# Per-request LoRA layer, then dense layer with top-two expert LoRA, both residual

A Trainium2 kernel in raw Bass, and a series of changes to it. Each change is traced through the code, then its result is given.

The kernel handles 4096 tokens in 32 tiles of 128, and every engine walks the tiles through `tile_loop`: seven passes over four unrolled tiles, then the last four outside the loop. The tensor engine transposes operands and multiplies into eight PSUM banks (`X`, `A` and `O` in pairs, `H` and `B`), while the scalar and vector engines split fp32 values into float32r high and low parts so that products keep their accuracy. The sync engine loads tiles and adapters and stores each half of `out_sb`; gpsimd sets constants and forms the low part of the first adapter. All order between engines comes from semaphores; inside the tile loop most of their counts grow with the tile number through `count(t, per, plus)`. The `ahead` memsets add one to each `out_ready[h]` and `out_stored[h]` before the first tile.

## The reference

~~~python
import numpy as np
import jax
import jax.numpy as jnp
def _softmax(x, axis=-1):
    return jax.nn.softmax(x, axis=axis)
def _gelu(x):
    return jax.nn.gelu(x, approximate=True)
def _silu(x):
    return jax.nn.silu(x)
def _sigmoid(x):
    return jax.nn.sigmoid(x)
def _layernorm(x, axis=-1, eps=1e-05):
    m = jnp.mean(x, axis=axis, keepdims=True)
    v = jnp.var(x, axis=axis, keepdims=True)
    return (x - m) / jnp.sqrt(v + eps)
def _scatter_add(tgt, idx, src, axis=0):
    return tgt.at[idx].add(src)
def _segment_sum(src, seg, n):
    return jax.ops.segment_sum(src, seg, n)
kernel_name = 'mk_cond_resid_d2_seqx_r4_ec8181'
def setup_inputs(seed: int=0):
    np.random.seed(seed)
    _w = jnp.asarray
    def _rec_inputs():
        import jax
        import jax.numpy as jnp
        _rk = jax.random.key(seed)
        x = -7.109e-05 + 0.9999 * jax.random.normal(jax.random.fold_in(_rk, 1), (64, 64, 1024), jnp.float32)
        _lenS = 64 - jax.random.randint(jax.random.fold_in(_rk, 7), (64,), 0, max(1, 64 // 4) + 1, jnp.int32)
        _lenS2 = 64 - jax.random.randint(jax.random.fold_in(_rk, 8), (64,), 0, max(1, 64 // 4) + 1, jnp.int32)
        itok_B_4_50 = jax.random.randint(jax.random.fold_in(_rk, 11), (64,), 4, 51, jnp.int32)
        itok_B_0_7 = jax.random.randint(jax.random.fold_in(_rk, 12), (64,), 0, 8, jnp.int32)
        return (x, itok_B_4_50, itok_B_0_7)
    x, itok_B_4_50, itok_B_0_7 = _rec_inputs()
    def _L0_cond_setup():
        import jax, jax.numpy as jnp
        import numpy as np
        RANK = 16
        ALPHA = 16.0
        SCALING = ALPHA / RANK
        key = jax.random.key(seed)
        k1, k2, k3, k4 = jax.random.split(key, 4)
        batch, n_tok, d_in, d_out, n_adapters, rank = (8, 512, 1024, 1024, 64, RANK)
        x = jax.random.normal(k1, (batch, n_tok, d_in), dtype=jnp.float32)
        A = jax.random.normal(k2, (n_adapters, d_out, rank), dtype=jnp.float32) * 0.02
        B = jax.random.normal(k3, (n_adapters, rank, d_in), dtype=jnp.float32)
        adapter_ids = jax.random.randint(k4, (batch,), 0, n_adapters, dtype=jnp.int32)
        return {'x': x, 'A': A, 'B': B, 'adapter_ids': adapter_ids}
    _L0_cond_all = _L0_cond_setup()
    _L0_cond_in = {k: v for k, v in _L0_cond_all.items() if k in ('A', 'B')}
    del _L0_cond_all
    def _L1_cond_setup():
        import jax, jax.numpy as jnp
        import numpy as np
        TOP_K = 2
        LANG_BIAS = 5.0
        SCALING = 32.0 / 16.0
        LANGUAGE_PAD_ID = -1
        key = jax.random.key(seed)
        ks = jax.random.split(key, 6)
        B, T, D, O, E, R = (4, 512, 1024, 1024, 8, 16)
        x = jax.random.normal(ks[0], (B, T, D), dtype=jnp.float32)
        language_ids = jax.random.randint(ks[1], (B,), 0, E).astype(jnp.int64)
        W = jax.random.normal(ks[2], (O, D), dtype=jnp.float32) * (1.0 / np.sqrt(D))
        Wr = jax.random.normal(ks[3], (E, D), dtype=jnp.float32) * (1.0 / np.sqrt(D))
        A = jax.random.normal(ks[4], (E, R, D), dtype=jnp.float32) * (1.0 / np.sqrt(D))
        Bm = jax.random.normal(ks[5], (O, R), dtype=jnp.float32) * 0.0
        Bm = jnp.broadcast_to(Bm, (E, O, R)) + jax.random.normal(ks[5], (E, O, R), dtype=jnp.float32) * 0.02
        return {'x': x, 'language_ids': language_ids, 'W': W, 'Wr': Wr, 'A': A, 'B': Bm}
    _L1_cond_all = _L1_cond_setup()
    _L1_cond_in = {k: v for k, v in _L1_cond_all.items() if k in ('W', 'Wr', 'A', 'B')}
    del _L1_cond_all
    return {'x': x, 'itok_B_4_50': itok_B_4_50, 'itok_B_0_7': itok_B_0_7, 'L0_cond_A': _L0_cond_in['A'], 'L0_cond_B': _L0_cond_in['B'], 'L1_cond_W': _L1_cond_in['W'], 'L1_cond_Wr': _L1_cond_in['Wr'], 'L1_cond_A': _L1_cond_in['A'], 'L1_cond_B': _L1_cond_in['B']}
def reference(x, itok_B_4_50, itok_B_0_7, L0_cond_A, L0_cond_B, L1_cond_W, L1_cond_Wr, L1_cond_A, L1_cond_B):
    import jax
    import jax.numpy as jnp
    def _L0_cond_ref(x, A, B, adapter_ids):
        import jax, jax.numpy as jnp
        import numpy as np
        RANK = 16
        ALPHA = 16.0
        SCALING = ALPHA / RANK
        B_req = B[adapter_ids]
        A_req = A[adapter_ids]
        Bx = jnp.einsum('bni,bri->bnr', x, B_req)
        out = jnp.einsum('bnr,bor->bno', Bx, A_req)
        return out * SCALING
    def _L1_cond_ref(x, language_ids, W, Wr, A, B):
        import jax, jax.numpy as jnp
        import numpy as np
        TOP_K = 2
        LANG_BIAS = 5.0
        SCALING = 32.0 / 16.0
        LANGUAGE_PAD_ID = -1
        base = jnp.einsum('btd,od->bto', x, W)
        E = Wr.shape[0]
        logits = jnp.einsum('btd,ed->bte', x.astype(jnp.float32), Wr.astype(jnp.float32))
        expert_targets = language_ids
        valid = expert_targets >= 0
        tgt = jnp.where(valid, expert_targets, 0)
        bias = jax.nn.one_hot(tgt, E, dtype=logits.dtype) * LANG_BIAS
        bias = jnp.where(valid[:, None], bias, 0.0)
        logits = logits + bias[:, None, :]
        topw, topi = jax.lax.top_k(logits, TOP_K)
        weights = jax.nn.softmax(topw, axis=-1)
        gates = jnp.sum(jax.nn.one_hot(topi, E, dtype=weights.dtype) * weights[..., None], axis=-2)
        gates = gates.astype(x.dtype)
        h = jnp.einsum('btd,erd->bter', x, A)
        lora_out = jnp.einsum('bter,bte,eor->bto', h, gates, B)
        return base + SCALING * lora_out
    x = x + _L0_cond_ref(x, L0_cond_A, L0_cond_B, itok_B_4_50)
    x = x + _L1_cond_ref(x, itok_B_0_7, L1_cond_W, L1_cond_Wr, L1_cond_A, L1_cond_B)
    return x
_drawn_inputs = setup_inputs
def setup_inputs(seed=0):
    import zlib
    import numpy as np
    out = dict(_drawn_inputs(seed))
    spreads = {}
    factors = {}
    for name, (base, spread) in spreads.items():
        noise = np.random.default_rng([zlib.crc32(name.encode()), seed]).standard_normal(out[name].shape)
        drawn = base * np.exp(spread * noise) if base else spread * noise
        out[name] = jnp.asarray(drawn.astype(out[name].dtype))
    for name, factor in factors.items():
        out[name] = (out[name] * factor).astype(out[name].dtype)
    return out
~~~

## The kernel

This version passes the check below.

~~~python
from contextlib import ExitStack
import concourse.bass as bass
from concourse import mybir
F32 = mybir.dt.float32
F32R = mybir.dt.float32r
I32 = mybir.dt.int32
U32 = mybir.dt.uint32
ALU = mybir.AluOpType
ACT = mybir.ActivationFunctionType
AX_X = mybir.AxisListType.X
P = 128
LANG_BIAS = 5.0
BANK = 512
def two_adapter_layers(nc, x, adapter_ids, lang_ids, l0_A, l0_B, l1_W, l1_Wr, l1_A, l1_B, out):
    NB, S, D = x.shape
    NAD, R, _ = l0_B.shape
    E = l1_Wr.shape[0]
    T = NB * S // P
    BPT = P // S
    TPG = P // (BPT * R)
    BPG = BPT * TPG
    G = T // TPG
    C = D // P
    CB = BANK // P
    HB = C // CB
    J = D // P
    ER = E * R
    NH = ER + E
    NW = D + NH
    BR = BPT * R
    assert ER == P and 4 * BR == P and T % TPG == 0 and HB == 2
    x_rows = x.rearrange("b s d -> (b s) d")
    out_rows = out.rearrange("b s d -> (b s) d")
    l0_A_rows = l0_A.rearrange("n (p j) r -> (n p) (j r)", j=J)
    l0_B_rows = l0_B.rearrange("n r d -> (n r) d")
    l1_A_rows = l1_A.rearrange("e r d -> (e r) d")
    with ExitStack() as ctx:
        def sb(name, shape, dt=F32):
            return ctx.enter_context(nc.sbuf_tensor(name, shape, dt))
        def bank(name):
            return ctx.enter_context(nc.psum_tensor(name, [P, BANK], F32))
        def sem(name):
            return ctx.enter_context(nc.semaphore(name))
        w_hi = sb("w_hi", [P, C, NW], F32R)
        w_lo = sb("w_lo", [P, C, NW], F32R)
        lb_hi = sb("lb_hi", [P, D], F32R)
        lb_lo = sb("lb_lo", [P, D], F32R)
        ident = sb("ident", [P, P])
        own_by_token = sb("own_by_token", [P, P])
        own = sb("own", [P, P])
        expert_no = sb("expert_no", [P, E])
        lang_bias = sb("lang_bias", [P, T, E])
        ahead = sb("ahead", [P, 2 * HB])
        aid = sb("aid", [1, NB], I32)
        lid = sb("lid", [P, NB], I32)
        lidf = sb("lidf", [P, T])
        w_in = sb("w_in", [P, 4, D])
        wr_in = sb("wr_in", [E, D])
        x_in = sb("x_in", [P, 2, D])
        a_in = sb("a_in", [P, 2, BPT, J * R])
        b_in = sb("b_in", [P, D])
        a_split = sb("a_split", [P, J, 4, BPT, R])
        a_t = sb("a_t", [P, D], F32R)
        b_t = sb("b_t", [P, C, TPG, 2, BR], F32R)
        xt_hi = sb("xt_hi", [P, C, P], F32R)
        xt_lo = sb("xt_lo", [P, C, P], F32R)
        bx = sb("bx", [P, BR])
        bx_split = sb("bx_split", [P, 2, 2, BR])
        bx_t = sb("bx_t", [P, P], F32R)
        x1_hi = sb("x1_hi", [P, 2, C, P], F32R)
        x1_lo = sb("x1_lo", [P, 2, C, P], F32R)
        logit = sb("logit", [P, E])
        top = sb("top", [P, 8])
        top_at = sb("top_at", [P, 8], U32)
        top_no = sb("top_no", [P, 2])
        expd = sb("expd", [P, 1])
        half_sum = sb("half_sum", [P, 1])
        weight = sb("weight", [P, 2])
        gate1 = sb("gate1", [P, E])
        gate2 = sb("gate2", [P, E])
        gate = sb("gate", [P, E])
        gated = sb("gated", [P, E, R])
        gt_hi = sb("gt_hi", [P, P], F32R)
        gt_lo = sb("gt_lo", [P, P], F32R)
        out_sb = sb("out_sb", [P, HB, BANK])
        X = [bank("x_bank0"), bank("x_bank1")]
        A = [bank("a_bank0"), bank("a_bank1")]
        O = [bank("o_bank0"), bank("o_bank1")]
        H = bank("h_bank")
        B = bank("b_bank")
        ids_in, b_loaded = map(sem, ("ids_in", "b_loaded"))
        x_loaded = [sem(f"x_loaded{k}") for k in range(2)]
        a_loaded = [sem(f"a_loaded{k}") for k in range(2)]
        w_loaded = [sem(f"w_loaded{i}") for i in range(4)]
        wr_loaded, lb_packed = map(sem, ("wr_loaded", "lb_packed"))
        zeros_set, consts_set, bias_ready, own_psum, own_ready = map(
            sem, ("zeros_set", "consts_set", "bias_ready", "own_psum", "own_ready"))
        w_psum, w_hi_ready, w_lo_ready, diag_ready = map(sem, ("w_psum", "w_hi_ready", "w_lo_ready", "diag_ready"))
        a_hi_ready, a_split_ready, at_psum, at_ready = map(
            sem, ("a_hi_ready", "a_split_ready", "at_psum", "at_ready"))
        bt_psum, bt_hi_ready, bt_ready = map(sem, ("bt_psum", "bt_hi_ready", "bt_ready"))
        xt_psum, xt_hi_ready, xt_lo_ready = map(sem, ("xt_psum", "xt_hi_ready", "xt_lo_ready"))
        bx_psum, bx_step, bxt_psum, bxt_ready = map(sem, ("bx_psum", "bx_step", "bxt_psum", "bxt_ready"))
        x1_psum, x1_hi_ready, x1_lo_ready = map(sem, ("x1_psum", "x1_hi_ready", "x1_lo_ready"))
        h_psum, gate_step, exp_ready, gt_psum, gt_ready = map(
            sem, ("h_psum", "gate_step", "exp_ready", "gt_psum", "gt_ready"))
        o_psum = sem("o_psum")
        out_ready = [sem(f"out{h}_ready") for h in range(HB)]
        out_stored = [sem(f"out{h}_stored") for h in range(HB)]
        tables_set = sem("tables_set")
        def count(t, per, plus=0):
            g, i = t
            return g * (TPG * per) + (i * per + plus)
        def slot_count(t, per):
            g, i = t
            return g * (TPG // 2 * per) + (i // 2 + 1) * per
        GATE = 11
        BX = 3
        NWB = D // P
        LB_SLOT = (NWB + 1) % 4
        LB_PACK = (NWB + 2) % 4
        def tile_loop(eng, body):
            with eng.Fori(0, G - 1) as g:
                for i in range(TPG):
                    body((g, i), False)
            for i in range(TPG):
                body((G - 1, i), i == TPG - 1)
        block = ctx.enter_context(nc.Block())
        @block.sync
        def _(sp):
            def load_x(t, slot):
                sp.dma_start(x_in[:, slot, :], x_rows[bass.ds(count(t, P), P), :]).then_inc(x_loaded[slot], 16)
            def adapter(no):
                return sp.value_load(aid[0:1, bass.ds(no, 1)], min_val=0, max_val=NAD - 1)
            def load_a(t, slot):
                for b in range(BPT):
                    rows = l0_A_rows[bass.ds(adapter(count(t, BPT, b)) * P, P), :]
                    sp.dma_start(a_in[:, slot, b, :], rows).then_inc(a_loaded[slot], 16)
            def load_b(g):
                for b in range(BPG):
                    rows = l0_B_rows[bass.ds(adapter(g * BPG + b) * R, R), :]
                    sp.dma_start(b_in[R * b:R * b + R, :], rows).then_inc(b_loaded, 16)
            sp.dma_start(aid[0:1, :], adapter_ids.rearrange("(a n) -> a n", a=1)).then_inc(ids_in, 16)
            sp.dma_start(lid[:, :], lang_ids.partition_broadcast(P)).then_inc(ids_in, 16)
            load_x((0, 0), 0)
            sp.dma_start(w_in[:, 0, :], l1_A_rows).then_inc(w_loaded[0], 16)
            sp.dma_start(wr_in[:, :], l1_Wr).then_inc(wr_loaded, 16)
            sp.wait_ge(ids_in, 32)
            load_b(0)
            load_a((0, 0), 0)
            load_a((0, 1), 1)
            load_x((0, 1), 1)
            def body(t, last):
                g, i = t
                final = isinstance(g, int) and i >= TPG - 2
                if not final:
                    sp.wait_ge(xt_psum, count(t, 2, 2))
                    load_x((g, i + 2), i % 2)
                    sp.wait_ge(a_split_ready, count(t, 2, 2))
                    load_a((g, i + 2), i % 2)
                if i == 0 and not isinstance(g, int):
                    sp.wait_ge(bt_psum, g * 2 + 2)
                    load_b(g + 1)
                for h in range(HB):
                    sp.wait_ge(out_ready[h], count(t, 1, 2))
                    sp.dma_start(out_rows[bass.ds(count(t, P), P), h * BANK:(h + 1) * BANK],
                                 out_sb[:, h, :]).then_inc(out_stored[h], 16)
            tile_loop(sp, body)
            for h in range(HB):
                sp.wait_ge(out_stored[h], 16 * T + 1)
        @block.gpsimd
        def _(pool):
            nc.gpsimd.memset(ident[:, :], 0.0).then_inc(zeros_set, 1)
            nc.gpsimd.memset(own_by_token[:, :], 0.0).then_inc(zeros_set, 1)
            for e in range(E):
                nc.gpsimd.memset(expert_no[:, e:e + 1], float(e)).then_inc(consts_set, 1)
            for h in range(HB):
                nc.gpsimd.memset(ahead[:, h:h + 1], 0.0).then_inc(out_ready[h], 1)
                nc.gpsimd.memset(ahead[:, HB + h:HB + h + 1], 0.0).then_inc(out_stored[h], 1)
            pool.wait_ge(zeros_set, 2)
            nc.gpsimd.affine_select(out=ident[:, :], in_=ident[:, :], compare_op=ALU.not_equal, fill=1.0,
                                    base=0, pattern=[[-1, P]], channel_multiplier=1).then_inc(consts_set, 1)
            for b in range(BPT):
                pool.wait_ge(consts_set, E + 1 + b)
                cols = own_by_token[S * b:S * b + S, :].rearrange("t (s b r) -> t s b r", b=BPT, r=R)[:, :, b, :]
                nc.gpsimd.memset(cols, 1.0).then_inc(consts_set, 1)
            def pack_l1_b():
                pool.wait_ge(w_loaded[LB_SLOT], 16 * ((NWB + 1) // 4 + 1))
                pool.wait_ge(w_psum, 2 * (NWB - 3 + 3))
                nc.gpsimd.tensor_copy(w_in[:, LB_PACK, :].rearrange("p (j e r) -> p e j r", j=J, e=E),
                                      w_in[:, LB_SLOT, :].rearrange("p (e j r) -> p e j r", e=E, j=J))\
                    .then_inc(lb_packed, 1)
            def a_lo_part(t):
                for b in range(BPT):
                    raw = a_in[:, t[1] % 2, b, :].rearrange("p (j r) -> p j r", r=R)
                    pool.wait_ge(a_hi_ready, count(t, BPT, b + 1))
                    for s in range(2):
                        sub = nc.gpsimd.tensor_tensor(a_split[:, :, 2 + s, b, :].bitcast(F32R), raw,
                                                      a_split[:, :, s, b, :], ALU.subtract)
                    sub.then_inc(a_split_ready, 1)
            pack_l1_b()
            def body(t, last):
                a_lo_part(t)
            tile_loop(pool, body)
        @block.tensor
        def _(pe):
            def turn(dst, src, start=True):
                k = src.shape[0]
                return pe.matmul(dst, src, ident[0:k, 0:k], start=start, stop=True, is_transpose=True,
                                 skip_group_check=True)
            def turn_chunks(src_of, banks, done):
                for h in range(HB):
                    for c in range(CB):
                        mm = turn(banks[h][:, c * P:(c + 1) * P], src_of(h * CB + c), start=(c == 0))
                    mm.then_inc(done, 1)
            def turn_x(n):
                pe.wait_ge(x_loaded[n[1] % 2], slot_count(n, 16))
                pe.wait_ge(x1_lo_ready, count(n, 2))
                turn_chunks(lambda c: x_in[:, n[1] % 2, c * P:(c + 1) * P], X, xt_psum)
            def turn_b(g):
                pe.wait_ge(b_loaded, g * (16 * BPG) + 16 * BPG)
                turn_chunks(lambda c: b_in[:, c * P:(c + 1) * P], A, bt_psum)
            def turn_a(n):
                pe.wait_ge(a_split_ready, count(n, 2, 2))
                turn_chunks(lambda c: a_split[:, c, :, :, :].rearrange("p s b r -> p (s b r)"), A, at_psum)
            def make_bx(n):
                g, i = n
                pe.wait_ge(bt_ready, (g if i < TPG else g + 1) * 2 + 2)
                pe.wait_ge(bxt_ready, count(n, 1))
                pe.wait_ge(xt_hi_ready, count(n, 2, 2))
                pe.wait_ge(xt_lo_ready, count(n, 2, 2))
                for c in range(C):
                    for k, xt in enumerate((xt_hi, xt_lo)):
                        mm = pe.matmul(B[:, 0:2 * BR], xt[:, c, :],
                                       b_t[:, c, i % TPG, :, :].rearrange("p s k -> p (s k)"),
                                       start=(c == 0 and k == 0), stop=(c == C - 1 and k == 1))
                mm.then_inc(bx_psum, 1)
            def turn_bx(n):
                pe.wait_ge(bx_step, count(n, BX, BX))
                turn(B[:, P:2 * P], bx_split[:, :, :, :].rearrange("p a s k -> p (a s k)")).then_inc(bxt_psum, 1)
            def add_l0(n):
                pe.wait_ge(bxt_ready, count(n, 1, 1))
                pe.wait_ge(at_ready, count(n, 2, 2))
                for h in range(HB):
                    for c in range(CB):
                        d = (h * CB + c) * P
                        mm = pe.matmul(X[h][:, c * P:(c + 1) * P], a_t[:, d:d + P], bx_t[:, :],
                                       start=False, stop=True, skip_group_check=True)
                    mm.then_inc(x1_psum, 1)
            def products(t):
                for c in range(C):
                    for xs, w in ((x1_hi, w_hi), (x1_hi, w_lo), (x1_lo, w_hi)):
                        yield c, xs[:, t[1] % 2, c, :], w
            def make_h(t):
                pe.wait_ge(x1_hi_ready, count(t, 2, 2))
                pe.wait_ge(x1_lo_ready, count(t, 2, 2))
                for k, (c, xs, w) in enumerate(products(t)):
                    mm = pe.matmul(H[:, 0:NH], xs, w[:, c, D:NW], start=(k == 0), stop=(k == 3 * C - 1))
                mm.then_inc(h_psum, 1)
            def make_o(t, h, lo, hi):
                if lo == 0:
                    pe.wait_ge(out_ready[h], count(t, 1, 1))
                for k, (c, xs, w) in enumerate(products(t)):
                    if lo <= k < hi:
                        pe.matmul(O[h][:, :], xs, w[:, c, h * BANK:(h + 1) * BANK], start=(k == 0), stop=False)
            def turn_gated(t):
                pe.wait_ge(gate_step, count(t, GATE, GATE))
                turn(H[:, 2 * P:3 * P], gated[:, :, :].rearrange("p e r -> p (e r)")).then_inc(gt_psum, 1)
            def add_lora(t, h):
                pe.wait_ge(gt_ready, count(t, 2, 2))
                for k, (gt, lb) in enumerate(((gt_hi, lb_hi), (gt_hi, lb_lo), (gt_lo, lb_hi))):
                    mm = pe.matmul(O[h][:, :], gt[:, :], lb[:, h * BANK:(h + 1) * BANK], start=False, stop=(k == 2))
                mm.then_inc(o_psum, 1)
            pe.wait_ge(consts_set, E + 1 + BPT)
            turn(B[:, 0:P], own_by_token[:, :]).then_inc(own_psum, 1)
            def weight_banks(k):
                return (A, O)[k % 2]
            def free_weight_banks(k):
                if k >= 2:
                    pe.wait_ge(w_lo_ready, 2 * (k - 1))
            pe.wait_ge(w_loaded[0], 16)
            turn_chunks(lambda c: w_in[:, 0, c * P:(c + 1) * P], weight_banks(0), w_psum)
            pe.wait_ge(wr_loaded, 16)
            for c in range(C):
                mm = turn(weight_banks(1)[0][:, c * E:(c + 1) * E], wr_in[:, c * P:(c + 1) * P])
            mm.then_inc(w_psum, 2)
            for ob in range(NWB):
                k = ob + 2
                free_weight_banks(k)
                pe.wait_ge(diag_ready, ob + 1)
                turn_chunks(lambda c: w_in[:, (ob + 1) % 4, c * P:(c + 1) * P], weight_banks(k), w_psum)
            k = NWB + 2
            free_weight_banks(k)
            pe.wait_ge(lb_packed, 1)
            turn_chunks(lambda j: w_in[:, LB_PACK, j * P:(j + 1) * P], weight_banks(k), w_psum)
            pe.wait_ge(w_lo_ready, 2 * (k - 1))
            pe.wait_ge(w_lo_ready, 2 * (k + 1))
            turn_b(0)
            turn_x((0, 0))
            pe.wait_ge(bt_ready, 2)
            turn_a((0, 0))
            make_bx((0, 0))
            turn_bx((0, 0))
            add_l0((0, 0))
            def body(t, last):
                g, i = t
                n = (g, i + 1)
                if not last:
                    turn_x(n)
                make_h(t)
                make_o(t, 0, 0, 8)
                if not last:
                    if i == TPG - 1:
                        pe.wait_ge(bt_ready, g * 2 + 4)
                    pe.wait_ge(at_ready, count(n, 2))
                    turn_a(n)
                    make_bx(n)
                make_o(t, 0, 8, 16)
                if not last:
                    turn_bx(n)
                turn_gated(t)
                make_o(t, 0, 16, 3 * C)
                if not last:
                    add_l0(n)
                add_lora(t, 0)
                if i == TPG - 2 and not isinstance(g, int):
                    pe.wait_ge(at_ready, count(n, 2, 2))
                    turn_b(g + 1)
                make_o(t, 1, 0, 3 * C)
                add_lora(t, 1)
            tile_loop(pe, body)
        @block.scalar
        def _(act):
            def w_dst(w, k, h):
                at = D if k == 0 else (k - 2) * P
                return w[:, h * CB:(h + 1) * CB, at:at + P]
            def bank_chunks(b):
                return b[:, :].rearrange("p (c m) -> p c m", c=CB)
            for k in range(1, 4):
                act.dma_start(w_in[:, k, :], l1_W[(k - 1) * P:k * P, :]).then_inc(w_loaded[k], 16)
            act.wait_ge(w_psum, 2)
            act.dma_start(w_in[:, 0, :], l1_W[3 * P:4 * P, :]).then_inc(w_loaded[0], 16)
            for k in range(NWB + 3):
                banks = (A, O)[k % 2]
                for h in range(HB):
                    act.wait_ge(w_psum, 2 * k + h + 1)
                    if k == 1:
                        if h == 0:
                            nc.scalar.copy(w_hi[:, :, D + ER:NW],
                                           banks[0][:, 0:C * E].rearrange("p (c e) -> p c e", e=E)).then_inc(w_hi_ready, 2)
                    elif k < NWB + 2:
                        nc.scalar.copy(w_dst(w_hi, k, h), bank_chunks(banks[h])).then_inc(w_hi_ready, 1)
                    else:
                        nc.scalar.copy(lb_hi[:, :].rearrange("k (p j) -> k j p", j=J)[:, h * CB:(h + 1) * CB, :],
                                       bank_chunks(banks[h])).then_inc(w_hi_ready, 1)
                if k >= 2:
                    nxt = k - 2 + 4
                    if nxt < NWB:
                        act.dma_start(w_in[:, (nxt + 1) % 4, :],
                                      l1_W[nxt * P:(nxt + 1) * P, :]).then_inc(w_loaded[(nxt + 1) % 4], 16)
                    elif nxt == NWB:
                        act.dma_start(w_in[:, (nxt + 1) % 4, :].rearrange("p (e f) -> p e f", e=E),
                                      l1_B.rearrange("e (p j) r -> p e (j r)", j=J)).then_inc(w_loaded[(nxt + 1) % 4], 16)
            def a_hi_part(n):
                act.wait_ge(a_loaded[n[1] % 2], slot_count(n, 16 * BPT))
                act.wait_ge(at_psum, count(n, 2))
                for b in range(BPT):
                    raw = a_in[:, n[1] % 2, b, :].rearrange("p (j r) -> p j r", r=R)
                    for s in range(2):
                        copy = nc.scalar.copy(a_split[:, :, s, b, :].bitcast(F32R), raw)
                    copy.then_inc(a_hi_ready, 1)
            def xt_hi_part(n):
                act.wait_ge(bx_psum, count(n, 1))
                for h in range(HB):
                    act.wait_ge(xt_psum, count(n, 2, h + 1))
                    nc.scalar.copy(xt_hi[:, h * CB:(h + 1) * CB, :], bank_chunks(X[h])).then_inc(xt_hi_ready, 1)
            def a_part(n):
                act.wait_ge(x1_psum, count(n, 2))
                for h in range(HB):
                    act.wait_ge(at_psum, count(n, 2, h + 1))
                    nc.scalar.copy(a_t[:, :].bitcast(F32).rearrange("k (p j) -> k j p", j=J)[:, h * CB:(h + 1) * CB, :].bitcast(F32R),
                                   bank_chunks(A[h])).then_inc(at_ready, 1)
            def x1_hi_part(n):
                for h in range(HB):
                    act.wait_ge(x1_psum, count(n, 2, h + 1))
                    nc.scalar.copy(x1_hi[:, n[1] % 2, h * CB:(h + 1) * CB, :], bank_chunks(X[h])).then_inc(x1_hi_ready, 1)
            def exp_part(t):
                act.wait_ge(gate_step, count(t, GATE, 2))
                nc.scalar.activation(expd[:, :], top[:, 0:1], ACT.Exp, bias=top[:, 1:2],
                                     scale=-1.0).then_inc(exp_ready, 1)
            def out_part(t, h):
                act.wait_ge(out_stored[h], count(t, 16, 1))
                act.wait_ge(o_psum, count(t, HB, h + 1))
                nc.scalar.copy(out_sb[:, h, :], O[h][:, :]).then_inc(out_ready[h], 1)
            a_hi_part((0, 0))
            xt_hi_part((0, 0))
            a_part((0, 0))
            x1_hi_part((0, 0))
            a_hi_part((0, 1))
            def body(t, last):
                n = (t[0], t[1] + 1)
                if not last:
                    xt_hi_part(n)
                exp_part(t)
                if not last:
                    a_part(n)
                    x1_hi_part(n)
                out_part(t, 0)
                if not (isinstance(t[0], int) and t[1] >= TPG - 2):
                    a_hi_part((t[0], t[1] + 2))
                out_part(t, 1)
            tile_loop(act, body)
        @block.vector
        def _(dve):
            def bank_chunks(b):
                return b[:, :].rearrange("p (c m) -> p c m", c=CB)
            def minus(dst, psum, hi):
                return nc.vector.tensor_tensor(dst, psum, hi.bitcast(F32), ALU.subtract)
            dve.wait_ge(ids_in, 32)
            for b in range(BPT):
                nc.vector.tensor_copy(lidf[S * b:S * b + S, :],
                                      lid[S * b:S * b + S, :].rearrange("p (t b) -> p t b", b=BPT)[:, :, b])\
                    .then_inc(bias_ready, 1)
            dve.wait_ge(consts_set, E + 1 + BPT)
            dve.wait_ge(bias_ready, BPT)
            nc.vector.tensor_tensor(lang_bias[:, :, :], lidf[:, :].unsqueeze(2).to_broadcast([P, T, E]),
                                    expert_no[:, :].unsqueeze(1).to_broadcast([P, T, E]),
                                    ALU.is_equal).then_inc(bias_ready, 1)
            dve.wait_ge(bias_ready, BPT + 1)
            nc.vector.tensor_scalar(lang_bias[:, :, :], lang_bias[:, :, :], LANG_BIAS, None,
                                    ALU.mult).then_inc(tables_set, 1)
            dve.wait_ge(own_psum, 1)
            nc.vector.tensor_copy(own[:, :], B[:, 0:P]).then_inc(own_ready, 1)
            def add_identity(ob):
                slot = (ob + 1) % 4
                dve.wait_ge(w_loaded[slot], 16 * ((ob + 1) // 4 + 1))
                diag = w_in[:, slot, ob * P:(ob + 1) * P]
                nc.vector.tensor_tensor(diag, diag, ident[:, :], ALU.add).then_inc(diag_ready, 1)
            for ob in range(2):
                add_identity(ob)
            for k in range(NWB + 3):
                banks = (A, O)[k % 2]
                at = D if k == 0 else (k - 2) * P
                for h in range(HB):
                    dve.wait_ge(w_hi_ready, 2 * k + h + 1)
                    if k == 1:
                        if h == 0:
                            minus(w_lo[:, :, D + ER:NW], banks[0][:, 0:C * E].rearrange("p (c e) -> p c e", e=E),
                                  w_hi[:, :, D + ER:NW]).then_inc(w_lo_ready, 2)
                    elif k < NWB + 2:
                        cols = (slice(None), slice(h * CB, (h + 1) * CB), slice(at, at + P))
                        minus(w_lo[cols], bank_chunks(banks[h]), w_hi[cols]).then_inc(w_lo_ready, 1)
                    else:
                        cols = (slice(None), slice(h * CB, (h + 1) * CB), slice(None))
                        minus(lb_lo[:, :].rearrange("k (p j) -> k j p", j=J)[cols], bank_chunks(banks[h]),
                              lb_hi[:, :].rearrange("k (p j) -> k j p", j=J)[cols]).then_inc(w_lo_ready, 1)
                if 2 <= k + 2 < NWB:
                    add_identity(k + 2)
            def xt_lo_part(n, h):
                dve.wait_ge(xt_hi_ready, count(n, 2, h + 1))
                cols = (slice(None), slice(h * CB, (h + 1) * CB), slice(None))
                minus(xt_lo[cols], bank_chunks(X[h]), xt_hi[cols]).then_inc(xt_lo_ready, 1)
            def b_part(g):
                for h in range(HB):
                    src = A[h][:, :].rearrange("p (c t k) -> p c t k", c=CB, t=TPG)
                    dve.wait_ge(bt_psum, g * 2 + (h + 1))
                    nc.vector.tensor_copy(b_t[:, h * CB:(h + 1) * CB, :, 0, :], src).then_inc(bt_hi_ready, 1)
                    dve.wait_ge(bt_hi_ready, g * 2 + (h + 1))
                    minus(b_t[:, h * CB:(h + 1) * CB, :, 1, :], src,
                          b_t[:, h * CB:(h + 1) * CB, :, 0, :]).then_inc(bt_ready, 1)
            def bx_part(n):
                dve.wait_ge(bx_psum, count(n, 1, 1))
                nc.vector.tensor_reduce(bx[:, :], B[:, 0:2 * BR].rearrange("p (s k) -> p k s", s=2), AX_X,
                                        ALU.add).then_inc(bx_step, 1)
                dve.wait_ge(bx_step, count(n, BX, 1))
                dve.wait_ge(bxt_psum, count(n, 1))
                twice = bx[:, :].unsqueeze(1).to_broadcast([P, 2, BR])
                nc.vector.tensor_copy(bx_split[:, :, 0, :].bitcast(F32R), twice).then_inc(bx_step, 1)
                dve.wait_ge(bx_step, count(n, BX, 2))
                nc.vector.tensor_tensor(bx_split[:, :, 1, :].bitcast(F32R), twice, bx_split[:, :, 0, :],
                                        ALU.subtract).then_inc(bx_step, 1)
            def bxt_part(n):
                dve.wait_ge(x1_psum, count(n, 2))
                dve.wait_ge(bxt_psum, count(n, 1, 1))
                nc.vector.tensor_tensor(bx_t[:, :], B[:, P:2 * P], own[:, :], ALU.mult).then_inc(bxt_ready, 1)
            def x1_lo_part(n):
                for h in range(HB):
                    dve.wait_ge(x1_hi_ready, count(n, 2, h + 1))
                    psum, src = X[h], x1_hi[:, n[1] % 2, h * CB:(h + 1) * CB, :]
                    minus(x1_lo[:, n[1] % 2, h * CB:(h + 1) * CB, :], bank_chunks(psum), src).then_inc(x1_lo_ready, 1)
            def gating(t, n, last):
                def after(k):
                    dve.wait_ge(gate_step, count(t, GATE, k))
                dve.wait_ge(h_psum, count(t, 1, 1))
                tile_bias = lang_bias[:, bass.ds(count(t, 1), 1), :].rearrange("p a e -> p (a e)")
                nc.vector.tensor_tensor(logit[:, :], H[:, ER:NH], tile_bias, ALU.add).then_inc(gate_step, 1)
                after(1)
                if not last:
                    xt_lo_part(n, 0)
                nc.vector.max(top[:, :], logit[:, :]).then_inc(gate_step, 1)
                after(2)
                if not last:
                    xt_lo_part(n, 1)
                nc.vector.max_index(top_at[:, :], top[:, :], logit[:, :]).then_inc(gate_step, 1)
                after(3)
                nc.vector.tensor_copy(top_no[:, :], top_at[:, 0:2]).then_inc(gate_step, 1)
                dve.wait_ge(exp_ready, count(t, 1, 1))
                nc.vector.tensor_scalar(half_sum[:, :], expd[:, :], 1.0, 0.5, ALU.add, ALU.mult).then_inc(gate_step, 1)
                after(5)
                nc.vector.reciprocal(weight[:, 0:1], half_sum[:, :]).then_inc(gate_step, 1)
                after(6)
                nc.vector.tensor_tensor(weight[:, 1:2], weight[:, 0:1], expd[:, :], ALU.mult).then_inc(gate_step, 1)
                after(7)
                nc.vector.tensor_scalar(gate1[:, :], expert_no[:, :], top_no[:, 0:1], weight[:, 0:1],
                                        ALU.is_equal, ALU.mult).then_inc(gate_step, 1)
                nc.vector.tensor_scalar(gate2[:, :], expert_no[:, :], top_no[:, 1:2], weight[:, 1:2],
                                        ALU.is_equal, ALU.mult).then_inc(gate_step, 1)
                after(9)
                nc.vector.tensor_tensor(gate[:, :], gate1[:, :], gate2[:, :], ALU.add).then_inc(gate_step, 1)
                after(10)
                nc.vector.tensor_tensor(gated[:, :, :], H[:, 0:ER].rearrange("p (e r) -> p e r", r=R),
                                        gate[:, :].unsqueeze(2).to_broadcast([P, E, R]),
                                        ALU.mult).then_inc(gate_step, 1)
            def gated_t_part(t):
                dve.wait_ge(gt_psum, count(t, 1, 1))
                nc.vector.tensor_copy(gt_hi[:, :], H[:, 2 * P:3 * P]).then_inc(gt_ready, 1)
                dve.wait_ge(gt_ready, count(t, 2, 1))
                minus(gt_lo[:, :], H[:, 2 * P:3 * P], gt_hi[:, :]).then_inc(gt_ready, 1)
            dve.wait_ge(tables_set, 1)
            dve.wait_ge(own_ready, 1)
            b_part(0)
            xt_lo_part((0, 0), 0)
            xt_lo_part((0, 0), 1)
            bx_part((0, 0))
            bxt_part((0, 0))
            x1_lo_part((0, 0))
            def body(t, last):
                g, i = t
                n = (g, i + 1)
                gating(t, n, last)
                if not last:
                    bx_part(n)
                    bxt_part(n)
                gated_t_part(t)
                if not last:
                    x1_lo_part(n)
                if i == TPG - 2 and not isinstance(g, int):
                    b_part(g + 1)
            tile_loop(dve, body)
_INS = ["x", "itok_B_4_50", "itok_B_0_7", "L0_cond_A", "L0_cond_B", "L1_cond_W", "L1_cond_Wr", "L1_cond_A", "L1_cond_B"]
def kernel(**inputs):
    import numpy as _np
    import concourse.bacc as _bacc
    from concourse import mybir as _mybir
    from concourse.bass_utils import run_bass_kernel_spmd as _run
    nc = _bacc.Bacc("TRN2", target_bir_lowering=False, num_devices=1)
    arrays, args = {}, []
    for name in _INS:
        a = _np.ascontiguousarray(inputs[name])
        arrays[f"in_{name}_dram"] = a
        args.append(nc.dram_tensor(f"in_{name}_dram", a.shape, _mybir.dt.from_np(a.dtype), kind="ExternalInput").ap())
    shape = inputs["x"].shape
    args.append(nc.dram_tensor("out_0_dram", shape, _mybir.dt.float32, kind="ExternalOutput").ap())
    two_adapter_layers(nc, *args)
    r = _run(nc, [arrays], core_ids=[0])
    return r.results[0]["out_0_dram"]
~~~

## The check

Each version is built for the chip and then run in the instruction-level simulator with its race detector on. The run must end, and the outputs must be finite and agree with the reference within bounds. A version can fail by a data race (a PSUM bank conflict among them), a semaphore race, a deadlock, NaN or inf, wrong values, a read of memory that it has not written, or a refusal by the build. The simulator fills memory that was never written with NaN and refuses most reads of bytes that still belong to an earlier tile.

## Change 1, to the kernel above

~~~diff
--- before.py
+++ after.py
@@ -50,7 +50,6 @@
         own = sb("own", [P, P])
         expert_no = sb("expert_no", [P, E])
         lang_bias = sb("lang_bias", [P, T, E])
-        ahead = sb("ahead", [P, 2 * HB])
         aid = sb("aid", [1, NB], I32)
         lid = sb("lid", [P, NB], I32)
         lidf = sb("lidf", [P, T])
@@ -162,21 +161,18 @@
                     sp.wait_ge(bt_psum, g * 2 + 2)
                     load_b(g + 1)
                 for h in range(HB):
-                    sp.wait_ge(out_ready[h], count(t, 1, 2))
+                    sp.wait_ge(out_ready[h], count(t, 1, 1))
                     sp.dma_start(out_rows[bass.ds(count(t, P), P), h * BANK:(h + 1) * BANK],
                                  out_sb[:, h, :]).then_inc(out_stored[h], 16)
             tile_loop(sp, body)
             for h in range(HB):
-                sp.wait_ge(out_stored[h], 16 * T + 1)
+                sp.wait_ge(out_stored[h], 16 * T)
         @block.gpsimd
         def _(pool):
             nc.gpsimd.memset(ident[:, :], 0.0).then_inc(zeros_set, 1)
             nc.gpsimd.memset(own_by_token[:, :], 0.0).then_inc(zeros_set, 1)
             for e in range(E):
                 nc.gpsimd.memset(expert_no[:, e:e + 1], float(e)).then_inc(consts_set, 1)
-            for h in range(HB):
-                nc.gpsimd.memset(ahead[:, h:h + 1], 0.0).then_inc(out_ready[h], 1)
-                nc.gpsimd.memset(ahead[:, HB + h:HB + h + 1], 0.0).then_inc(out_stored[h], 1)
             pool.wait_ge(zeros_set, 2)
             nc.gpsimd.affine_select(out=ident[:, :], in_=ident[:, :], compare_op=ALU.not_equal, fill=1.0,
                                     base=0, pattern=[[-1, P]], channel_multiplier=1).then_inc(consts_set, 1)
@@ -252,6 +248,7 @@
                     for xs, w in ((x1_hi, w_hi), (x1_hi, w_lo), (x1_lo, w_hi)):
                         yield c, xs[:, t[1] % 2, c, :], w
             def make_h(t):
+                pe.wait_ge(gt_ready, count(t, 2))
                 pe.wait_ge(x1_hi_ready, count(t, 2, 2))
                 pe.wait_ge(x1_lo_ready, count(t, 2, 2))
                 for k, (c, xs, w) in enumerate(products(t)):
@@ -259,7 +256,7 @@
                 mm.then_inc(h_psum, 1)
             def make_o(t, h, lo, hi):
                 if lo == 0:
-                    pe.wait_ge(out_ready[h], count(t, 1, 1))
+                    pe.wait_ge(out_ready[h], count(t, 1))
                 for k, (c, xs, w) in enumerate(products(t)):
                     if lo <= k < hi:
                         pe.matmul(O[h][:, :], xs, w[:, c, h * BANK:(h + 1) * BANK], start=(k == 0), stop=False)
@@ -389,7 +386,7 @@
                 nc.scalar.activation(expd[:, :], top[:, 0:1], ACT.Exp, bias=top[:, 1:2],
                                      scale=-1.0).then_inc(exp_ready, 1)
             def out_part(t, h):
-                act.wait_ge(out_stored[h], count(t, 16, 1))
+                act.wait_ge(out_stored[h], count(t, 16))
                 act.wait_ge(o_psum, count(t, HB, h + 1))
                 nc.scalar.copy(out_sb[:, h, :], O[h][:, :]).then_inc(out_ready[h], 1)
             a_hi_part((0, 0))
@@ -518,10 +515,12 @@
                 after(9)
                 nc.vector.tensor_tensor(gate[:, :], gate1[:, :], gate2[:, :], ALU.add).then_inc(gate_step, 1)
                 after(10)
+                dve.wait_ge(gt_psum, count(t, 1))
                 nc.vector.tensor_tensor(gated[:, :, :], H[:, 0:ER].rearrange("p (e r) -> p e r", r=R),
                                         gate[:, :].unsqueeze(2).to_broadcast([P, E, R]),
                                         ALU.mult).then_inc(gate_step, 1)
             def gated_t_part(t):
+                dve.wait_ge(o_psum, count(t, HB))
                 dve.wait_ge(gt_psum, count(t, 1, 1))
                 nc.vector.tensor_copy(gt_hi[:, :], H[:, 2 * P:3 * P]).then_inc(gt_ready, 1)
                 dve.wait_ge(gt_ready, count(t, 2, 1))
~~~

The change removes `ahead` and its increments of `out_ready` and `out_stored`, lowers the waits on those semaphores by one, and adds waits on `gt_ready`, `gt_psum` and `o_psum`. Two things are to be checked: whether every wait on `out_ready[h]` and `out_stored[h]` still names the event it named before, and whether each added wait is met by an increment that does not itself depend on that wait.

Let k = 4g + i be the number of tile `t`. In the kernel above, an `ahead` memset gives each `out_ready[h]` one increment and `out_part` gives one per tile. The store's wait at k + 2 meant the copy of tile k, and `make_o`'s wait at k + 1 meant the copy of tile k - 1. Without the memset those events stand at k + 1 and k, the new counts. For `out_stored[h]`, k stores make 16k, the count in `out_part`, and 32 stores make 512, which is `16 * T`. Every wait keeps its event.

`gt_ready` at 2k needs `gated_t_part` through tile k - 1; `add_lora` of tile k - 1 already waits for that count earlier on PE. `gt_psum` at k needs `turn_gated` through tile k - 1, which `gated_t_part` of tile k - 1 has already awaited on DVE. `o_psum` at 2k needs both `add_lora` calls through tile k - 1. On PE these stand before `make_h` of tile k, whose `h_psum` starts `gating`. No added wait feeds itself.

Verdict: it passes the check.

Result: the version passed the check.

## Change 2, on top of change 1

~~~diff
--- before.py
+++ after.py
@@ -256,7 +256,7 @@
                 mm.then_inc(h_psum, 1)
             def make_o(t, h, lo, hi):
                 if lo == 0:
-                    pe.wait_ge(out_ready[h], count(t, 1))
+                    pe.wait_ge(out_ready[h], count(t, 1, 1))
                 for k, (c, xs, w) in enumerate(products(t)):
                     if lo <= k < hi:
                         pe.matmul(O[h][:, :], xs, w[:, c, h * BANK:(h + 1) * BANK], start=(k == 0), stop=False)
~~~

The change raises the count on `out_ready[h]` for which `make_o` waits before its first matmul of tile `t` from `count(t, 1)` to `count(t, 1, 1)`. Two things are to be checked: whether the increment that brings `out_ready[h]` to that count can come before `make_o(t, h, ...)` starts, and whether `out_part` has read the previous tile from `O[h]` before that bank is overwritten.

`out_ready[h]` has one source, the copy `nc.scalar.copy(out_sb[:, h, :], O[h][:, :])` in `out_part`, one increment per tile. For the first tile `count(t, 1, 1)` is 1, so `make_o(t, 0, 0, 8)` waits for the first tile's own copy while the semaphore stands at 0. That copy waits for `o_psum` to reach 1, and the increment is made by `add_lora(t, 0)`, which PE issues after all three parts of `make_o(t, 0, ...)`.

ACT stops even earlier. In its first body `a_part(n)` precedes `out_part(t, 0)` and needs `at_psum` at 3. `turn_a((0, 0))` left 2, and the third increment belongs to `turn_a(n)`, which stands after `make_o(t, 0, 0, 8)` on PE. PE waits for ACT's copy, and ACT waits for PE's transpose.

As for `O[h]`, a count equal to the tile number already shows that the previous tile was copied out, so no data is overwritten. The extra one asks for a copy of a result not yet computed, and the circle closes on the first tile.

Verdict: it deadlocks.

Result: the version deadlocked.

~~~text
DeadlockException: Deadlock detected!
simulate(): machine quiescent with 28 timeline(s) still parked — deadlock:
  core 0 I-1125: parked on DeviceAcquire { device: Engine { engine: PE, component: WAIT_STAGE }, role: OTHER, parts: DeviceParts { mask: 65535, mode: 0 } }
  core 0 I-1125: parked on SemWait { wait: SyncWait { sync_type: semaphore, id: 144, ant_name: Some("out0_ready"), wait_mode: sem_ge_reg, wait_value: None, wait_reg: Some("PE_tmp_1122") }, receive_overhead_ns: 29 }
  core 0 I-1126: parked on DeviceAcquire { device: Engine { engine: PE, component: WAIT_STAGE }, role: OTHER, parts: DeviceParts { mask: 65535, mode: 0 } }
  core 0 I-1127: parked on DeviceAcquire { device: Engine { engine: PE, component: WAIT_STAGE }, role: OTHER, parts: DeviceParts { mask: 65535, mode: 0 } }
[cut]
~~~

## Change 3, on top of change 1

~~~diff
--- before.py
+++ after.py
@@ -248,7 +248,6 @@
                     for xs, w in ((x1_hi, w_hi), (x1_hi, w_lo), (x1_lo, w_hi)):
                         yield c, xs[:, t[1] % 2, c, :], w
             def make_h(t):
-                pe.wait_ge(gt_ready, count(t, 2))
                 pe.wait_ge(x1_hi_ready, count(t, 2, 2))
                 pe.wait_ge(x1_lo_ready, count(t, 2, 2))
                 for k, (c, xs, w) in enumerate(products(t)):
~~~

The change removes from `make_h` the wait for `gt_ready` to reach `count(t, 2)`. Two things are to be checked: whether the remaining waits on `x1_hi_ready` and `x1_lo_ready` place `make_h(t)` after the reads of `H[:, 2 * P:3 * P]` in `gated_t_part` for the previous tile, and whether they also place it after the reads of `H[:, 0:NH]` in `gating` for that tile.

Let k be the number of tile `t`. `gated_t_part` of tile k - 1 reads `H[:, 2 * P:3 * P]` twice, each read adding 1 to `gt_ready`, which ends at 2k. On DVE, `x1_lo_part(n)` for tile k follows `gated_t_part` in the same body, so the `x1_lo_ready` that `make_h` awaits is raised by later instructions of that queue. PE also holds a direct wait: `add_lora` of tile k - 1 waits for `gt_ready` at `count(t, 2, 2)`, which is 2k for that tile, and stands before `make_h` of tile k. The removed wait asked for the same 2k, so this place holds.

`gating` of tile k - 1 reads `H[:, ER:NH]` at its first step and `H[:, 0:ER]` at its eleventh, and `after(10)` puts the first ten steps before the eleventh. `turn_gated` of tile k - 1 waits for `gate_step` at 11k, and PE issues it before `make_h` of tile k. Both reads of the bank are complete by then. The first tile has no earlier reader, and its removed count was 0.

Verdict: it passes the check.

Result: the version passed the check.

## Change 4, to the kernel above

~~~diff
--- before.py
+++ after.py
@@ -252,6 +252,7 @@
                     for xs, w in ((x1_hi, w_hi), (x1_hi, w_lo), (x1_lo, w_hi)):
                         yield c, xs[:, t[1] % 2, c, :], w
             def make_h(t):
+                pe.wait_ge(gt_ready, count(t, 2))
                 pe.wait_ge(x1_hi_ready, count(t, 2, 2))
                 pe.wait_ge(x1_lo_ready, count(t, 2, 2))
                 for k, (c, xs, w) in enumerate(products(t)):
@@ -259,7 +260,7 @@
                 mm.then_inc(h_psum, 1)
             def make_o(t, h, lo, hi):
                 if lo == 0:
-                    pe.wait_ge(out_ready[h], count(t, 1, 1))
+                    pe.wait_ge(out_ready[h], count(t, 1))
                 for k, (c, xs, w) in enumerate(products(t)):
                     if lo <= k < hi:
                         pe.matmul(O[h][:, :], xs, w[:, c, h * BANK:(h + 1) * BANK], start=(k == 0), stop=False)
~~~

The change adds to `make_h` a wait for `gt_ready` to reach `count(t, 2)` and lowers the wait on `out_ready[h]` in `make_o` to `count(t, 1)`. Two things are to be checked: whether the added wait in `make_h` is met by increments that need nothing from `make_h(t)`, and whether `out_part` has read the previous tile from `O[h]` before `make_o` writes that bank.

Let k be the number of tile `t`. `gt_ready` gains 2 per tile in `gated_t_part`, so the added wait at 2k needs only tiles before k. `add_lora` of tile k - 1 already waits for 2k earlier on PE. The first place holds.

In the kernel above, `ahead` still gives `out_ready[h]` one increment ahead of any copy. The copy of tile k - 1 therefore brings it to k + 1, and `count(t, 1)` is only k. On the second tile `make_o(t, 0, 0, 8)` waits for `out_ready[0]` at 1, and the memset alone meets that.

No other wait covers the copy. The `x1_hi_ready` awaited in `make_h` for the second tile comes from `x1_hi_part(n)`, which ACT issues just before `out_part(t, 0)` of the first tile. `x1_lo_ready` and `gt_ready` come from DVE, which waits for nothing in `out_part`. PE can thus start overwriting `O[0]` while ACT reads the first tile out of that bank, over the same 128 partitions: a PSUM bank conflict.

Verdict: it fails with a data race.

Result: the version failed with a data race.

~~~text
PsumBankConflict: PSUM bank conflict (core 0): PE WRITE(o_bank0) and the earlier Activation READ(o_bank0) both use PSUM bank 4, partitions 0-31, and nothing orders them: the earlier instruction is Activation instruction #52 and engine PE is only synchronized with Activation instructions through #51. Two engines may not access one 2048-byte PSUM bank within the same 32-partition quadrant at the same time, reads included and whether or not their bytes overlap (here partitions 0-127 on Activation and 0-127 on PE): the bank is one single-ported RAM per partition and the hardware does not arbitrate. On trn2 the NEFF runs to completion and NRT reports TRAINIUM_NC_ERROR_TYPE_PSUM_COLLISION (NRT_EXEC_COMPLETED_WITH_ERR, code 1004), a colliding read can return corrupted data and a colliding Activation or DVE write is mostly dropped; measured for every pairing of a PE write, an Activation read or write and a DVE read or write in one block, clean across quadrants and across banks. Order the two with a semaphore wait, or put them on different banks. (neuron-cc's scheduler fences such pairs, in a pass concourse does not run; Tile serializes the accesses to each PSUM bank.)
[cut]
~~~

## Change 5, on top of change 1

~~~diff
--- before.py
+++ after.py
@@ -520,7 +520,6 @@
                                         gate[:, :].unsqueeze(2).to_broadcast([P, E, R]),
                                         ALU.mult).then_inc(gate_step, 1)
             def gated_t_part(t):
-                dve.wait_ge(o_psum, count(t, HB))
                 dve.wait_ge(gt_psum, count(t, 1, 1))
                 nc.vector.tensor_copy(gt_hi[:, :], H[:, 2 * P:3 * P]).then_inc(gt_ready, 1)
                 dve.wait_ge(gt_ready, count(t, 2, 1))
~~~

The change removes from `gated_t_part` the wait for `o_psum` to reach `count(t, HB)`. Two things are to be checked: whether `gt_psum` at `count(t, 1, 1)` proves that both `add_lora` calls of the previous tile have finished reading `gt_hi` before it is rewritten, and whether the same order holds for `gt_lo`, written after the wait on `gt_ready`.

Let k be the number of tile `t`. `gt_hi` is read on PE by `add_lora(t, 0)` and `add_lora(t, 1)`, as the stationary operand. `gt_psum` gains 1 per tile, attached to the transpose in `turn_gated`, so `count(t, 1, 1)` = k + 1 is reached when `turn_gated` of tile k completes. On PE both `add_lora` calls of tile k - 1 stand in that tile's body, and `turn_gated` of tile k comes in the next one. The Trainium skill's page on the tensor engine states that matmuls start and complete in program order. At k + 1 every matmul that read the old `gt_hi` is therefore complete, and `tensor_copy` may rewrite it.

`gt_lo` is read by the third matmul of each `add_lora`, so the same completion covers it. Its write stands after both `dve.wait_ge(gt_psum, count(t, 1, 1))` and the wait for `gt_ready` at 2k + 1, which orders it behind the new `gt_hi`. It cannot start before the `gt_psum` count has been seen. The first tile has no earlier reader of either buffer.

Verdict: it passes the check.

Result: the version passed the check.

## Change 6, to the kernel above

~~~diff
--- before.py
+++ after.py
@@ -167,7 +167,7 @@
                                  out_sb[:, h, :]).then_inc(out_stored[h], 16)
             tile_loop(sp, body)
             for h in range(HB):
-                sp.wait_ge(out_stored[h], 16 * T + 1)
+                sp.wait_ge(out_stored[h], 16 * T)
         @block.gpsimd
         def _(pool):
             nc.gpsimd.memset(ident[:, :], 0.0).then_inc(zeros_set, 1)
~~~

The change lowers the sync engine's final wait on each `out_stored[h]` from `16 * T + 1` to `16 * T`, leaving the `ahead` increments in place. Two things are to be checked: whether `out_stored[h]` at `16 * T` proves that the last store from `out_sb[:, h, :]` has fully landed, and whether nothing else at the end of the kernel needs `out_stored[h]` to have reached its full count.

`out_stored[h]` receives 1 from the `ahead` memset and 16 from each of the 32 stores of that half, 513 in all. The memset's 1 is always in the count, since `out_part` of the first tile waits for `out_stored[h]` at 1 and the first store waits for that copy. After 31 stores the semaphore is at 1 + 496 = 497. The lowered wait for `16 * T` = 512 is then met by 15 of the last store's 16 increments.

The Trainium skill's page on DMA says that the increments come from engines finishing independently, and that only the full 16 means all data has landed. At 512 one engine's share of the last `out_sb[:, h, :]` can still be on its way.

No later line needs 513: `out_part` of the last tile waits for 497, and SP has no instruction after this loop. That leaves this wait as the only guard on the last store of each half. It can pass part-way through that store, which is a semaphore race.

Verdict: it fails with a semaphore race.

Result: the version failed with a semaphore race.

~~~text
SemaphoreRace: SP (I-798) waits for semaphore $146 out0_stored >= 512, which can be met part-way through SP (I-794) (incremented it to 513): on hardware the wait may pass before all of it has landed.
~~~

## Change 7, on top of change 1

~~~diff
--- before.py
+++ after.py
@@ -515,7 +515,6 @@
                 after(9)
                 nc.vector.tensor_tensor(gate[:, :], gate1[:, :], gate2[:, :], ALU.add).then_inc(gate_step, 1)
                 after(10)
-                dve.wait_ge(gt_psum, count(t, 1))
                 nc.vector.tensor_tensor(gated[:, :, :], H[:, 0:ER].rearrange("p (e r) -> p e r", r=R),
                                         gate[:, :].unsqueeze(2).to_broadcast([P, E, R]),
                                         ALU.mult).then_inc(gate_step, 1)
~~~

The change removes the wait for `gt_psum` to reach `count(t, 1)` before `gating` writes `gated`. Two things are to be checked: whether another wait already places that write after `turn_gated` of the previous tile has read `gated`, and whether that order also holds across the back edge of `tile_loop` and into the tiles after its loop.

Let k be the number of tile `t`. `gated` is written once per tile by DVE at the end of `gating` and read by PE in `turn_gated`, whose transpose adds 1 to `gt_psum`. The read for tile k - 1 is complete when `gt_psum` reaches k. DVE has already waited for that: `gated_t_part` of tile k - 1 contains `dve.wait_ge(gt_psum, count(t, 1, 1))`, which for that tile is k. It stands in the previous body, before `gating` of tile k. The removed line asked for the same number a second time.

The call `gated_t_part(t)` in DVE's body is under no condition, so it runs for every tile. Over the back edge, tile (g, 3) waits for 4g + 4, and the next tile (g + 1, 0) needs `count(t, 1)` = 4(g + 1), the same value. Into the tiles after the loop, (6, 3) waits for 28, and (7, 0) needs 28. The count contains `g` and only grows, so the earlier wait still holds. The first tile needs 0.

Verdict: it passes the check.

Result: the version passed the check.
